# A change to a kernel

A Trainium2 kernel in raw Bass. Each change is traced through the code before it is run; then its result is given, and at the end why.

## The inputs

From the reference program:

~~~python
kernel_name = 'mk_adaln_d1_jaxref_r4_e501ff'
_drawn_inputs = setup_inputs
def setup_inputs(seed: int=0):
    np.random.seed(seed)
    _w = jnp.asarray
    def _L0_attn_setup():
        import jax, jax.numpy as jnp
        import numpy as np
        N_HEAD = 16
        key = jax.random.key(seed)
        k1, k2, k3 = jax.random.split(key, 3)
        B, T, C = (4, 512, 512)
        x = jax.random.normal(k1, (B, T, C), dtype=jnp.float32)
        W_attn = jax.random.normal(k2, (3 * C, C), dtype=jnp.float32) * 0.02
        W_proj = jax.random.normal(k3, (C, C), dtype=jnp.float32) * 0.02
        return {'x': x, 'W_attn': W_attn, 'W_proj': W_proj}
    _L0_attn_in = _L0_attn_setup()
    def _L0_ffn_setup():
        import jax, jax.numpy as jnp
        import numpy as np
        B, P = (32, 64)
        DIMS = [512, 1024, 1024, 512]
        key = jax.random.key(seed)
        ks = jax.random.split(key, 7)
        def lin(k, fan_out, fan_in):
            s = 1.0 / np.sqrt(fan_in)
            return jax.random.uniform(k, (fan_out, fan_in), jnp.float32, -s, s)
        return {'classifier_input': jax.random.normal(ks[0], (B, P, DIMS[0]), jnp.float32), 'W1': lin(ks[1], DIMS[1], DIMS[0]), 'b1': jax.random.uniform(ks[2], (DIMS[1],), jnp.float32, -0.02, 0.02), 'W2': lin(ks[3], DIMS[2], DIMS[1]), 'b2': jax.random.uniform(ks[4], (DIMS[2],), jnp.float32, -0.02, 0.02), 'W3': lin(ks[5], DIMS[3], DIMS[2]), 'b3': jax.random.uniform(ks[6], (DIMS[3],), jnp.float32, -0.02, 0.02)}
    _L0_ffn_in = _L0_ffn_setup()
    _L0_c = _w((lambda *s: np.random.randn(*s).astype(np.float32) * 0.05)(8, 512))
    _L0_wmod = _w((lambda *s: np.random.randn(*s).astype(np.float32) * 0.05)(512, 6 * 512) * 512 ** (-0.5))
    _d = {'L0_attn_x': _L0_attn_in['x'], 'L0_attn_W_attn': _L0_attn_in['W_attn'], 'L0_attn_W_proj': _L0_attn_in['W_proj'], 'L0_ffn_W1': _L0_ffn_in['W1'], 'L0_ffn_b1': _L0_ffn_in['b1'], 'L0_ffn_W2': _L0_ffn_in['W2'], 'L0_ffn_b2': _L0_ffn_in['b2'], 'L0_ffn_W3': _L0_ffn_in['W3'], 'L0_ffn_b3': _L0_ffn_in['b3'], 'L0_c': _L0_c, 'L0_wmod': _L0_wmod}
    _x0 = _d['L0_attn_x']
    _d['L0_attn_x'] = jax.random.normal(jax.random.fold_in(jax.random.key(seed), 1), (8, 512, 512), dtype=_x0.dtype)
    del _x0
    return _d
def setup_inputs(seed=0):
    import zlib
    import numpy as np
    out = dict(_drawn_inputs(seed))
    spreads = {}
    factors = {'L0_attn_W_attn': 8.0,
     'L0_attn_W_proj': 8.0,
     'L0_ffn_W1': 10.56,
     'L0_ffn_b1': 64.0,
     'L0_ffn_b2': 64.0,
     'L0_ffn_b3': 63.723,
     'L0_ffn_W2': 2.973}
    for name, (base, spread) in spreads.items():
        noise = np.random.default_rng([zlib.crc32(name.encode()), seed]).standard_normal(out[name].shape)
        drawn = base * np.exp(spread * noise) if base else spread * noise
        out[name] = jnp.asarray(drawn.astype(out[name].dtype))
    for name, factor in factors.items():
        out[name] = (out[name] * factor).astype(out[name].dtype)
    return out
~~~

## The kernel

This version passes the check below. Parts that the changes do not touch are left out, as marked.

~~~python
from contextlib import ExitStack
import concourse.bass as bass
from concourse import mybir
F32 = mybir.dt.float32
F32R = mybir.dt.float32r
F16 = mybir.dt.float16
BF16 = mybir.dt.bfloat16
ALU = mybir.AluOpType
ACT = mybir.ActivationFunctionType
AX = mybir.AxisListType
P = 128
B, T, C = 8, 512, 512
H, D = 16, 32
F = 1024
NC_ = C // P
# ... lines 16 to 27 left out
def f32(ap):
    return ap.bitcast(F32)
def wait_apart(engine, sem, value, held):
    engine.wait_ge(*held)
    engine.wait_ge(sem, value)
class Memory:
# ... lines 34 to 39 left out
    def sem(self, name):
        return self.ctx.enter_context(self.nc.semaphore(name))
# ... lines 42 to 44 left out
        mem = Memory(nc, ctx)
# ... lines 46 to 71 left out
TURN, QK, V = "turn", "qk", "v"
def qk(f):
    return [(QK, f, c) for c in range(NC_)]
# ... lines 75 to 77 left out
SEQUENCE = [(TURN, c) for c in range(NC_)] + qk(0) + qk(1) + qk(2) + qk(3) + values(0, 0) + values(0, 1) \
    + values(0, 2) + qk(4) + values(0, 3) + qk(5) + qk(6) + qk(7) \
# ... lines 80 to 92 left out
CARRIED = [[item for item, at in zip(SEQUENCE[sum(PER_SLOT):], CARRIED_AT) if at == u] for u in range(UNITS)]
assert sum(PER_SLOT) + len(CARRIED_AT) == len(SEQUENCE)
def last_item(item):
    return item[0] == TURN or item[-1] == (NC_ - 1 if item[0] == QK else 1)
# ... lines 97 to 102 left out
def unit_of(item):
    return item if item[0] == TURN else item[:-1]
# ... lines 105 to 107 left out
def layer_program(nc, mem, x, wqkv_t, c_t, wmod, ident, mod_cols, attn_dram, gate_dram, y_dram, y2_dram, x2_dram,
# ... lines 109 to 141 left out
            sign = gmem.sb("gate_sign", [B, 2, C])
            gates = gmem.sb("gates", [B, 2, C])
        stack.append(amem.sb("stack3", [P, 2, 4, T], F32R))
        v = amem.sb("v_parts", [P, NT, H, VW], BF16)
        with ExitStack() as rows_ctx:
            mod_rows = Memory(nc, rows_ctx).sb("mod_rows", [B, 2, 2, C])
        prob = amem.sb("prob", [P, UNITS, 512])
        with ExitStack() as wm_ctx:
            wm = Memory(nc, wm_ctx).sb("wmod_sb", [P, 2, NC_, C])
        prob_hi = amem.sb("prob_hi", [P, 2, UNITS, 512], F16)
        prob_lo = amem.sb("prob_lo", [P, 2, UNITS, 512], F16)
        o_sum = amem.sb("o_sum", [P, 2, NT, 2, D])
        o_rcp = amem.sb("o_rcp", [P, 2, NT, 2, 1])
        o = amem.sb("o_rows", [P, 2, NT, P])
        score_bank, key_bank, lin_bank = amem.banks("score", 2), amem.banks("key_score", 2), amem.banks("lin", 2)
        o_bank, turn_bank = amem.banks("o_bank", 1)[0], amem.banks("turn", 1)[0]
    c_in, gates_out = mem.sem("c_in"), mem.sem("gates_out")
    raw_in = [mem.sem(f"raw_in{k}") for k in range(len(W_ORDER))]
    wm_in = [mem.sem(f"wm_in{j}") for j in range(2)]
    pool_step, exp_done, silu_step, mod_mm, mod_row, mod_turned, mod_taken, gate_row, gate_step, w_hi, w_lo = (
        mem.sem(n) for n in ("pool_step", "exp_done", "silu_step", "mod_mm", "mod_row", "mod_turned", "mod_taken",
                             "gate_row", "gate_step", "w_hi", "w_lo"))
    wm_gate_in = mem.sem("wm_gate_in")
# ... lines 165 to 171 stand in the diff
    score_done, score_taken, max_hi, turn_done, turn_taken = (
        mem.sem(n) for n in ("score_done", "score_taken", "max_hi", "turn_done", "turn_taken"))
    max_in = [mem.sem(f"max_in{p}") for p in range(PAIRS)]
    key_done, prob_ready, lo_dve, lo_pool, pv_done, o_taken, o_scaled, consts, ones_ready = (
        mem.sem(n) for n in ("key_done", "prob_ready", "lo_dve", "lo_pool", "pv_done", "o_taken", "o_scaled",
                             "consts", "ones_ready"))
    o_out = [mem.sem(f"o_out{g}") for g in range(2)]
    LIN_CREDITS, SCORE_CREDITS, KEY_CREDITS, PV_CREDITS, SCALED_CREDITS, V_CREDITS = 2, 2, 2, 4, 2, 2
    O_CREDITS = 1
    STACK_DMAS = 3 * 4
    MOD_STEPS, GATE_STEPS = 2, 8
    WARM_UP = 16
    V_UNITS = 2 * NT
    def lin_no(n, unit):
        return LIN * n + ORDER.index(unit)
    def w_block(tile, k):
        return tile[:, :, W_ORDER[k]:W_ORDER[k] + W_BLOCK]
    def w_part(part, k):
        first = W_ORDER[k]
        if first < 2 * C:
            return wqk[:, part, :, first:first + W_BLOCK]
        return wv[:, part, :, first - 2 * C:first - 2 * C + W_BLOCK]
    def w_ready(f):
        at = (f % 2) * C + f // 2 * P
        return 1 + max(k for k, first in enumerate(W_ORDER) if first <= at < first + W_BLOCK)
    def load_mod(engine, i):
        column, half = MOD_LOADS[i]
        dst, arrived = (wm[:, half], wm_in[half]) if i < 4 else (wm_gate[:], wm_gate_in)
# ... lines 200 to 203 left out
    def turn_bank_of(n, c):
        return score_bank[c - 2] if n == 0 and c >= 2 else lin_bank_of((TURN, c))
    def full_of(n, c):
        return o[:, c - 2].rearrange("p t n -> p (t n)") if n == 0 and c >= 2 else full[:, c % 2, :]
# ... lines 208 to 251 left out
    class Released:
        def query_key_weights(self, engine):
            engine.wait_ge(lin_done, lin_no(B - 1, (QK, 2 * GROUPS - 1)) + 1)
        def unit_reached(self, engine, p, u):
            if p < PAIRS:
                engine.wait_ge(score_done, unit_no(B - 1, p, u) + 1)
            elif p < PAIRS + 2:
                engine.wait_ge(key_done, unit_no(B - 1, p - 2, u) + 1)
        def projections(self, engine):
            engine.wait_ge(lin_done, LIN * B)
        def projections_taken(self, engine):
            engine.wait_ge(lin_taken, LIN_CREDITS + LIN * B)
# ... lines 264 to 268 left out
        def key_scores(self, engine, pair):
            engine.wait_ge(key_done, unit_no(B - 1, pair, UNITS))
# ... lines 271 to 292 left out
    with nc.Block() as block:
        @block.sync
        def _(sp):
            def load_x(n):
                for t in range(NT):
                    sp.dma_start(xt[:, t, :], x[n, t * P:(t + 1) * P, :]).then_inc(x_in[t], 16)
            def load_stack(n, g):
                sp.wait_ge(lin_taken, LIN_CREDITS + lin_no(n, (QK, 2 * g + 1)) + 1)
                if n == 0 and g == 0:
                    sp.sem_inc(stack_in[0], 16 * STACK_DMAS)
                    for j in range(4):
                        for block_row in range(3):
                            load_rows(g, block_row, j, first_stack_in[j])
                    return
                if n == 0 and g == 3:
                    sp.wait_ge(gates_out, 16)
                for block_row in range(3):
                    for j in range(4):
                        load_rows(g, block_row, j, stack_in[g])
            def load_rows(g, block_row, j, arrived):
                q_part, k_part = ((0, 0), (1, 0), (0, 1))[block_row]
                src = f32(qk_parts[32 * j:32 * j + 32, g % 2, :, :, :]).rearrange("p s l n -> p (s l) n")
                step = 2 + k_part - q_part
                sp.dma_start(f32(stack[g][32 * block_row:32 * block_row + 32, :, j, :]),
                             src[:, q_part:q_part + step + 1:step, :]).then_inc(arrived, 16)
            def after_item(n, item):
                if item[0] == QK and item[1] % 2 and last_item(item):
                    load_stack(n, item[1] // 2)
# ... lines 321 to 326 stand in the diff
            for half in range(2):
                sp.wait_ge(mod_mm, half + 1)
                load_mod(sp, 2 + half)
            load_mod(sp, 4)
            for item in before_first():
                after_item(0, item)
            def slot(b, p, first, more):
                if first and p == 0:
                    wait_apart(sp, lin_done, lin_no(b, (TURN, NC_ - 1)) + 1, (o_out[0], 16))
                    load_x(b + 1)
                if p == NEXT_FROM + 1 and b + 2 < B:
                    wait_apart(sp, lin_done, lin_no(b + 1, (TURN, NC_ - 1)) + 1, (o_out[0], 16))
                    load_x(b + 2)
                for u in range(UNITS):
                    if first and (p, u) == (3, 0):
                        sp.wait_ge(gate_step, GATE_STEPS)
                        sp.dma_start(gate_dram.rearrange("b (g n) -> b g n", g=2), gates[:]).then_inc(gates_out, 16)
                    for n, item in work(b, p, u, more):
                        after_item(n, item)
                    done = behind(b, p, 4, first)
                    if u == store_unit(b, p) and done and done[1] % 2:
                        g = done[1] // 2
                        wait_apart(sp, o_scaled, SCALED_CREDITS + PAIRS * done[0] + done[1] + 1, (o_out[0], 16))
# ... lines 350 to 363 left out
        def _(pool):
# ... lines 365 to 367 left out
            nc.gpsimd.memset(mask_qk[:], 0.0).then_inc(pool_step, 1)
            nc.gpsimd.memset(mask_kq[:], 0.0).then_inc(pool_step, 1)
            pool.wait_ge(consts, 1)
            pool.wait_ge(pool_step, 4)
            for m in (ident, ident_bf):
                nc.gpsimd.affine_select(out=m[:], in_=m[:], compare_op=ALU.not_equal, fill=1.0, base=0,
                                        pattern=[[-1, P]], channel_multiplier=1).then_inc(pool_step, 1)
            nc.gpsimd.affine_select(out=mask_qk[:], in_=mask_qk[:], compare_op=ALU.is_ge, fill=MASKED, base=0,
                                    pattern=[[-1, P]], channel_multiplier=1).then_inc(pool_step, 1)
            nc.gpsimd.affine_select(out=mask_kq[:], in_=mask_kq[:], compare_op=ALU.is_ge, fill=MASKED, base=0,
                                    pattern=[[1, P]], channel_multiplier=-1).then_inc(pool_step, 1)
            pool.sem_inc(lo_pool, len(LO_ON_POOL))
            pool.sem_inc(o_scaled, SCALED_CREDITS)
            def ones(g):
                pool.wait_ge(ones_ready, g + 1)
                nc.gpsimd.memset(f32(stack[g][3 * D:3 * D + 2, 1, :, :]), 1.0).then_inc(ones_ready, 1)
            def inverse_deviation(n):
                pool.wait_ge(var_ready, n + 1)
                nc.gpsimd.tensor_tensor(rstd[:], var_eps[:], minus_half[:], ALU.pow).then_inc(rstd_ready, 1)
            nc.gpsimd.memset(v[:, :, :, 3 * D:VW], 1.0).then_inc(ones_ready, 1)
            ones(0)
            pool.wait_ge(ones_ready, 2)
            inverse_deviation(0)
# ... lines 391 to 396 stand in the diff
                if item[0] != V or not last_item(item):
                    return
                g, t = item[1:3]
                hs = slice(g * H // 2, (g + 1) * H // 2)
                rest = full[:, ORDER.index((V, g, t)) % 2, 0:C // 2].rearrange("p (h d) -> p h d", d=D)
                pool.wait_ge(v_mid_ready, v_no(n, g, t) + 1)
                nc.gpsimd.tensor_tensor(v[:, t, hs, 0:D], rest, v[:, t, hs, 2 * D:3 * D], ALU.subtract)\
# ... lines 404 to 409 stand in the diff
            pool.wait_ge(ones_ready, 3)
            def values_until(p):
                return V_CREDITS + sum(item[0] == V and last_item(item)
                                       for item in before_first() + [i for q in range(p) for s in WORK[q] for i in s])
            def slot(b, p, first, more):
                if first and p == 1:
                    pool.wait_ge(w_lo, len(W_ORDER))
                    pool.wait_ge(v_split, values_until(1))
                    ones(2)
                    pool.wait_ge(ones_ready, 4)
                if first and p == 4:
                    pool.wait_ge(mod_mm, 6)
                    pool.wait_ge(gates_out, 16)
                    pool.wait_ge(v_split, values_until(4))
                    pool.wait_ge(lo_pool, 3 * len(LO_ON_POOL))
                    ones(3)
                    pool.wait_ge(ones_ready, 1 + GROUPS)
                for u in range(UNITS):
                    key = behind(b, p, 2, first)
                    if key and u in LO_ON_POOL:
                        pool.wait_ge(prob_ready, KEY_CREDITS + unit_no(*key, u) + 1)
                        nc.gpsimd.tensor_tensor(prob_lo[:, key[1] % 2, u, :], prob[:, u, :],
                                                prob_hi[:, key[1] % 2, u, :], ALU.subtract).then_inc(lo_pool, 1)
# ... lines 433 to 453 left out
        def _(act):
# ... lines 455 to 457 left out
            act.sem_inc(prob_ready, KEY_CREDITS)
            act.sem_inc(turn_taken, 1)
            act.sem_inc(max_in[PAIRS - 1], 32)
            def modulate(n, c):
                if c == 0:
                    act.wait_ge(mod_ready, n + 1)
                if c < 2:
                    act.wait_ge(v_split, V_CREDITS - 1 + c + V_UNITS * n)
                elif n:
                    act.wait_ge(h_low, NC_ * n + c - 1)
                nc.scalar.activation(full_of(n, c), turn_bank_of(n, c)[:], ACT.Identity,
                                     scale=mod_now[:, NC_ + c:NC_ + c + 1], bias=mod_now[:, c:c + 1])\
                    .then_inc(lin_act, 1)
            def qk_hi(f):
                nc.scalar.copy(qk_parts[:, f // 2 % 2, f % 2, 0, :], lin_bank_of((QK, f))[:]).then_inc(lin_act, 1)
            def v_high_parts(n, g, t):
# ... lines 474 to 476 left out
                nc.scalar.copy(v[:, t, hs, D:2 * D], heads(lin_bank_of((V, g, t))[:, 0:C // 2])).then_inc(lin_act, 1)
            def v_middle_parts(n, g, t):
                hs = slice(g * H // 2, (g + 1) * H // 2)
                rest = full[:, ORDER.index((V, g, t)) % 2, 0:C // 2].rearrange("p (h d) -> p h d", d=D)
                act.wait_ge(lin_taken, LIN_CREDITS + lin_no(n, (V, g, t)) + 1)
                nc.scalar.copy(v[:, t, hs, 2 * D:3 * D], rest).then_inc(v_mid_ready, 1)
            def after_item(n, item, very_first=False):
# ... lines 484 to 486 left out
                if item[0] == QK and item[1] % 2 == 0 and not (very_first and item[1] < 4):
                    g = item[1] // 2
                    act.wait_ge(stack_in[(g - 2) % GROUPS], 16 * STACK_DMAS * (n + 1 if g >= 2 else n))
                    if n == 0 and g == 2:
                        for j in range(4):
                            act.wait_ge(first_stack_in[j], 16 * 3)
                act.wait_ge(lin_done, lin_no(n, unit) + 1)
                if item[0] == TURN:
                    modulate(n, item[1])
                elif item[0] == QK:
                    qk_hi(item[1])
                else:
                    v_high_parts(n, item[1], item[2])
            def weights_high(k):
                act.wait_ge(raw_in[k], 16)
                nc.scalar.copy(w_part(0, k), w_block(raw, k)).then_inc(w_hi, 1)
            act.wait_ge(c_in, 16)
            nc.scalar.activation(silu[:], cc[:], ACT.Exp, scale=-1.0).then_inc(exp_done, 1)
            def take_row(s, j):
                act.wait_ge(mod_mm, 2 * s + j + 1)
                nc.scalar.copy(mod_rows[:, s, j], key_bank[j][0:B, :]).then_inc(mod_row, 1)
            def take_gate(g):
                act.wait_ge(mod_mm, 4 + g + 1)
                act.wait_ge(w_lo, len(W_ORDER))
# ... lines 511 to 521 stand in the diff
                    for k in range(3, len(W_ORDER)):
                        weights_high(k)
            def slot(b, p, first, more):
                if first and p == 2:
                    act.wait_ge(mod_turned, 2)
                for u in range(UNITS):
                    if first and p == 0 and u in (2, 4):
                        take_row(1, u // 2 - 1)
                    if first and (p, u) == (1, 2):
                        take_gate(0)
                        load_mod(act, 5)
                    if first and (p, u) == (2, 3):
                        take_gate(1)
                    key = behind(b, p, 2, first)
                    if key:
                        n, q = key
                        bank = key_bank[(UNITS * q + u) % 2]
                        act.wait_ge(key_done, unit_no(n, q, u) + 1)
                        if u == 0:
                            act.wait_ge(pv_done, PV_CREDITS + H * n + 2 * (q - 2) + 2)
                        nc.scalar.activation(prob_hi[:, q % 2, u, :], bank[:], ACT.Exp, scale=SOFTMAX_SCALE,
                                             bias=P_SHIFT)
                        if u in LO_ON_DVE:
                            act.wait_ge(lo_dve, len(LO_ON_DVE) * (PAIRS * n + q) + LO_ON_DVE.index(u) + 1)
# ... lines 546 to 566 left out
        def _(dve):
            dve.sem_inc(lin_taken, LIN_CREDITS)
            dve.sem_inc(v_split, V_CREDITS)
            dve.sem_inc(score_taken, SCORE_CREDITS)
            dve.sem_inc(lo_dve, len(LO_ON_DVE))
            dve.sem_inc(o_taken, O_CREDITS)
# ... lines 573 to 582 left out
            def take_mod(n):
                nc.vector.tensor_copy(mod_now[:], mod_cols[:, 0, :, n]).then_inc(mod_ready, 1)
            def normalise(n, tiles):
                dve.wait_ge(rstd_ready, n + 1)
                for t in tiles:
                    nc.vector.tensor_scalar(xt[:, t, :], xt[:, t, :], mean_var[:, t, 0:1], rstd[:, t:t + 1],
                                            ALU.subtract, ALU.mult).then_inc(x_norm, 1)
            def h_high(n, c):
                nc.vector.tensor_scalar(h[:, 0, c, :], turn_bank_of(n, c)[:], mod_now[:, NC_ + c:NC_ + c + 1],
                                        mod_now[:, c:c + 1], ALU.mult, ALU.add).then_inc(lin_taken, 1)
            def qk_lo(f):
                nc.vector.tensor_tensor(qk_parts[:, f // 2 % 2, f % 2, 1, :], lin_bank_of((QK, f))[:],
                                        f32(qk_parts[:, f // 2 % 2, f % 2, 0, :]), ALU.subtract).then_inc(lin_taken, 1)
            def heads(ap):
                return ap.rearrange("p (h d) -> p h d", d=D)
            def v_rest(n, g, t):
                hs = slice(g * H // 2, (g + 1) * H // 2)
                before = v_before(g, t)
                if before:
                    dve.wait_ge(v_split, V_CREDITS + V_UNITS * n + before)
                rest = heads(full[:, ORDER.index((V, g, t)) % 2, 0:C // 2])
                nc.vector.tensor_tensor(rest, heads(lin_bank_of((V, g, t))[:, 0:C // 2]), v[:, t, hs, D:2 * D],
                                        ALU.subtract).then_inc(lin_taken, 1)
            def after_item(n, item):
# ... lines 607 to 613 stand in the diff
                if item[0] == QK:
# ... lines 615 to 620 stand in the diff
                                        ALU.subtract).then_inc(w_lo, 1)
            def take_columns(s):
                dve.wait_ge(mod_turned, s + 1)
                at = s * 2 * NC_ * B
                made = o_bank[:, at:at + 2 * NC_ * B].rearrange("p (j b) -> p j b", b=B)
                nc.vector.tensor_copy(mod_cols[:, s, 0:NC_, :], made[:, 0:NC_]).then_inc(mod_taken, 1)
                nc.vector.tensor_scalar_add(mod_cols[:, s, NC_:2 * NC_, :], made[:, NC_:2 * NC_], 1.0)\
                    .then_inc(mod_taken, 1)
            def gate_part(g, i):
                made = 4 * g
                if i == 0:
                    dve.wait_ge(gate_row, g + 1)
                    nc.vector.tensor_scalar(sign[:, g], gates[:, g], 0.0, 0.5, ALU.is_ge, ALU.subtract)\
                        .then_inc(gate_step, 1)
                elif i == 1:
                    dve.wait_ge(gate_step, made + 1)
                    nc.vector.tensor_tensor(gates[:, g], gates[:, g], sign[:, g], ALU.mult).then_inc(gate_step, 1)
                elif i == 2:
                    dve.wait_ge(gate_step, made + 2)
                    nc.vector.tensor_scalar(gates[:, g], gates[:, g], GATE_FLOOR / 2, 4.0, ALU.max, ALU.mult)\
                        .then_inc(gate_step, 1)
                else:
                    dve.wait_ge(gate_step, made + 3)
                    nc.vector.tensor_tensor(gates[:, g], gates[:, g], sign[:, g], ALU.mult).then_inc(gate_step, 1)
            dve.wait_ge(exp_done, 1)
            nc.vector.tensor_scalar_add(silu[:], silu[:], 1.0).then_inc(silu_step, 1)
            dve.wait_ge(silu_step, 1)
            nc.vector.reciprocal(silu[:], silu[:]).then_inc(silu_step, 1)
            dve.wait_ge(silu_step, 2)
            nc.vector.tensor_tensor(silu[:], silu[:], cc[:], ALU.mult).then_inc(silu_step, 1)
# ... lines 651 to 664 stand in the diff
            def gather_output(n, q, hh):
                dve.wait_ge(pv_done, PV_CREDITS + H * n + 2 * q + hh + 1)
                if hh == 0:
                    dve.wait_ge(o_scaled, PAIRS * n + q + 1)
                parts = o_bank[:, 0:NT * VW].rearrange("p (t w) -> p t w", t=NT)
                nc.vector.tensor_reduce(o_sum[:, q % 2, :, hh, :],
                                        parts[:, :, 0:3 * D].rearrange("p t (k d) -> p t d k", k=3),
                                        axis=AX.X, op=ALU.add)
                nc.vector.reciprocal(o_rcp[:, q % 2, :, hh, :], parts[:, :, 3 * D:VW]).then_inc(o_taken, 1)
            def slot(b, p, first, more):
                for u in range(UNITS):
                    if first and p == 0 and u in (1, 3):
                        weights_low(4 + u // 2)
                    if first and (p, u) == (2, 0):
                        take_columns(1)
                    if first and p in (2, 3) and u:
                        gate_part(p - 2, u - 1)
                    turned = behind(b, p, 1, first)
                    if u == 2 and turned:
                        n, q = turned
                        dve.wait_ge(turn_done, PAIRS * n + q + 1)
                        dve.wait_ge(max_in[(q - 1) % PAIRS], 32 * (n + 1 if q else n))
                        nc.vector.tensor_scalar_mul(max_rows[:, 0, :], turn_bank[0:2 * NT, 0:P], -1.0)\
                            .then_inc(max_hi, 1)
                        dve.wait_ge(max_hi, PAIRS * n + q + 1)
                        nc.vector.scalar_tensor_tensor(
                            out=max_rows[:, 1, :], in0=turn_bank[0:2 * NT, 0:P], scalar=-1.0,
                            in1=f32(max_rows[:, 0, :]), op0=ALU.mult, op1=ALU.subtract).then_inc(turn_taken, 1)
# ... lines 693 to 707 left out
                    if key and u in LO_ON_DVE:
                        dve.wait_ge(prob_ready, KEY_CREDITS + unit_no(*key, u) + 1)
                        nc.vector.tensor_tensor(prob_lo[:, key[1] % 2, u, :], prob[:, u, :],
                                                prob_hi[:, key[1] % 2, u, :], ALU.subtract).then_inc(lo_dve, 1)
                    for n, item in work(b, p, u, more):
                        after_item(n, item)
                    stats_of = row_step(STATS_AT, SECOND_STATS_AT, b, p, u)
                    if stats_of:
                        n, t = stats_of
                        row_stats(n, (t,))
                        if t == NT - 1:
                            variance(n)
                            take_mod(n)
                    rows_of = row_step(NORM_AT, SECOND_NORM_AT, b, p, u)
                    if rows_of:
                        n, t = rows_of
                        normalise(n, (t,))
                    if not more:
                        early(p, u)
            early, mlp_rest = mlp_dve(dve)
            over_batches(dve, slot)
            mlp_rest()
        @block.tensor
        def _(pe):
            def turn(n, c):
                if c == 0:
                    pe.wait_ge(x_norm, NT * (n + 1))
                bank = turn_bank_of(n, c)
                for t in range(NT):
# ... lines 737 to 744 stand in the diff
                for k, (wl, hl) in enumerate(TERMS):
                    mm = nc.tensor.matmul(lin_bank_of((QK, f))[:], wqk[:, wl, c, at:at + P], h[:, hl, c, :],
                                          start=(c == 0 and k == 0), stop=(c == NC_ - 1 and k == 2))
                return mm
            def v_terms(n, g, t, i):
                at = g * C // 2
                if isinstance(n, int) and n == 0 and i == 0:
                    pe.wait_ge(w_lo, 1 + W_ORDER.index(2 * C + at))
                for c in (2 * i, 2 * i + 1):
                    for k, (wl, hl) in enumerate(TERMS):
                        mm = nc.tensor.matmul(lin_bank_of((V, g, t))[:, 0:C // 2], h[:, hl, c, t * P:(t + 1) * P],
                                              wv[:, wl, c, at:at + C // 2],
                                              start=(c == 0 and k == 0), stop=(c == NC_ - 1 and k == 2))
                return mm
# ... lines 759 to 764 stand in the diff
                    mm = turn(n, item[1])
                elif item[0] == QK:
                    mm = qk_terms(n, item[1], item[2])
                else:
                    mm = v_terms(n, *item[1:])
                if last_item(item):
                    mm.then_inc(lin_done, 1)
            def warm_up():
                for _ in range(WARM_UP):
                    nc.tensor.matmul(score_bank[0][:], ident_bf[:], ident_bf[:].unsqueeze(1).broadcast_to([P, NT, P]),
                                     start=True, stop=True)
            def condition_row(bank, weights):
                for c in range(NC_):
                    mm = nc.tensor.matmul(bank[0:B, :], silu[:, c, :], weights[:, c, :],
                                          start=(c == 0), stop=(c == NC_ - 1))
                mm.then_inc(mod_mm, 1)
            def mod_row_of(s, j):
                pe.wait_ge(wm_in[j], 16 * (s + 1))
                if s:
                    pe.wait_ge(mod_row, j + 1)
                condition_row(key_bank[j], wm[:, j])
            def mod_columns(s):
                for j in (SHIFT, SCALE):
                    pe.wait_ge(mod_row, 2 * s + j + 1)
                    for block in range(NC_):
                        at = ((s * 2 + j) * NC_ + block) * B
                        mm = nc.tensor.transpose(o_bank[:, at:at + B], mod_rows[:, s, j, block * P:(block + 1) * P],
                                                 ident[0:B, 0:B])
                mm.then_inc(mod_turned, 1)
            def gate_row_of(g):
                pe.wait_ge(wm_gate_in, 16 * (g + 1))
                if g == 0:
                    pe.wait_ge(mod_row, 3)
                else:
                    pe.wait_ge(mod_taken, 2 * MOD_STEPS)
                condition_row((key_bank[0], o_bank)[g], wm_gate)
            pe.sem_inc(pv_done, PV_CREDITS)
            pe.wait_ge(pool_step, 8)
            warm_up()
            pe.wait_ge(silu_step, 3)
# ... lines 805 to 811 stand in the diff
                    mod_columns(0)
            def masks(b, p, u, key):
                if p < PAIRS:
                    bank = score_bank[(UNITS * p + u) % 2]
                    pe.wait_ge(score_taken, unit_no(b, p, u) + 1)
                    nc.tensor.matmul(diagonals(bank, u, False), ident_bf[:], mask_for(mask_qk, u),
                                     start=True, stop=False, skip_group_check=True)
                if key:
                    bank = key_bank[(UNITS * key[1] + u) % 2]
                    pe.wait_ge(prob_ready, unit_no(*key, u) + 1)
                    nc.tensor.matmul(diagonals(bank, u, True), ident_bf[:], mask_for(mask_kq, u),
                                     start=True, stop=False, skip_group_check=True)
            def scores_by_query(b, p, u):
                bank = score_bank[(UNITS * p + u) % 2]
                if u == 0:
                    pe.wait_ge(stack_in[p // 2], 16 * STACK_DMAS * (b + 1))
                if b == 0 and p < 2 and u in (0, 2):
                    pe.wait_ge(first_stack_in[2 * p + u // 2], 16 * 3)
                for _, hh, t, col in (r for r in BY_QUERY if r[0] == u):
                    head, n = 2 * p + hh, P * (t + 1)
                    rows = stack[head // 4][0:3 * D, :, head % 4, :]
                    mm = nc.tensor.matmul(bank[:, col:col + n], rows[:, 0, t * P:(t + 1) * P], rows[:, 1, 0:n],
                                          start=False, stop=True,
                                          skip_group_check=True)
# ... lines 836 to 865 left out
            def slot(b, p, first, more):
# ... lines 867 to 873 left out
                for u in range(UNITS):
# ... lines 875 to 898 left out
                    turns = [item for n, item in items if item[0] == TURN]
# ... lines 900 to 969 left out
def mlp(nc, mem, x, attn_dram, gate_dram, y_dram, y2_dram, x2_dram, wproj_t, w1_t, w2_t, w3_t, b1_c, b2_c, b3, ident,
        mod_cols, out, stats, mean_var, var_eps, rstd, minus_half, b1_cols, b2_cols, shift, released):
    middle_ctx, contract_ctx = ExitStack(), ExitStack()
    with middle_ctx:
        mmem = Memory(nc, middle_ctx)
        w2_pairs = {s: twins(mmem, f"w2_{s}", [P, 2, 4, 512]) for s in (1, 5, 2, 0, 4, 3, 6)}
        w2_whole, w2 = ({s: pair[i] for s, pair in w2_pairs.items()} for i in range(2))
# ... lines 977 to 983 left out
    with contract_ctx:
# ... lines 985 to 991 left out
        w3_whole, w3 = ({s: pair[i] for s, pair in w3_pairs.items()} for i in range(2))
# ... lines 993 to 999 left out
    w1_whole, w1 = zip(*(twins(mem, f"w1_{s}", [P, 2, 2, 512]) for s in range(STEPS)))
# ... lines 1001 to 1014 left out
    ring_whole, ring = zip(*(twins(mem, f"op{i}", [P, 2, 4, HB]) for i in range(3)))
# ... lines 1016 to 1019 left out
    late_whole, late = zip(first_op, second_op, third_op, fourth_op, fifth_op, sixth_op, seventh_op)
# ... lines 1021 to 1024 left out
    const_in, gb_in = mem.sem("const_in"), mem.sem("gb_in")
    at_in = mem.sem("at_in")
    proj_in = [mem.sem(f"proj_in{i}") for i in range(2)]
    w1_in = [mem.sem(f"w1_in{i}") for i in range(4)]
    w2_in = [mem.sem(f"w2_in{i}") for i in range(5)]
    w3_in = [mem.sem(f"w3_in{i}") for i in range(4)]
    ga_in = [mem.sem(f"ga_in{i}") for i in range(2)]
    x_in = [mem.sem(f"res_in{i}") for i in range(2)]
    x2_out = [mem.sem(f"x2_out{i}") for i in range(2)]
    blk_in = [mem.sem(f"blk_in{i}") for i in range(4)]
    y_out = [mem.sem(f"y_out{i}") for i in range(4)]
    y2_out = [mem.sem(f"y2_out{i}") for i in range(STEPS)]
    late_in = [mem.sem(f"late_in{i}") for i in range(STEPS)]
    xs_in, xs_out = mem.sem("xs_in"), mem.sem("xs_out")
    x2_in = [mem.sem(f"x2_in{i}") for i in range(2)]
    gate_in = [mem.sem(f"gate_in{i}") for i in range(2)]
    out_done = [mem.sem(f"out_done{i}") for i in range(2)]
    (w_sum, w_hi, w_ready, att_hi, att_lo, proj_taken, x2_ready, aggr_done, var_ready, rstd_ready, x_norm, rows_act,
     gb_b3_ready, xs_ready, minus_mean, aux_done, op_hi, op_ready, op_sum, prod_done, p1_done, post_done, relu_done, g_done,
     add_done, y_sum, consts) = (mem.sem(n) for n in (
# ... lines 1045 to 1091 left out
    def sync_side(sp):
# ... lines 1093 to 1117 left out
        def load_block(n, i):
# ... lines 1119 to 1125 left out
            elif i >= 2:
# ... lines 1127 to 1140 left out
        def load_late(n, s):
# ... lines 1142 to 1144 left out
            elif s in (0, 5):
                sp.wait_ge(op_sum, sum_no(n - 1, 3) + 1)
                sp.wait_ge(op_ready, op_no(n - 1, {0: 0, 5: 6}[s]) + 1)
            elif s == 6:
# ... lines 1149 to 1172 left out
        def early(p, u):
# ... lines 1174 to 1181 left out
            elif at < 8:
                load_proj(at - 4)
            elif at < 12:
# ... lines 1185 to 1187 left out
            elif at == 12:
                released.query_key_parts(sp)
                load_ga(0)
            elif at < 15:
                load_w1(0, at - 13)
            elif at < 19:
                load_at_tile(1, at - 15)
            elif at == 19:
                load_ga(1)
            elif at < 26:
# ... lines 1198 to 1203 left out
            elif at < 30:
                load_x_tile(1, at - 26)
            elif at == 30:
# ... lines 1207 to 1354 left out
    def act_side(act):
# ... lines 1356 to 1378 left out
        def hi(n, s):
# ... lines 1380 to 1383 left out
            elif s in RAW_OPS:
# ... lines 1385 to 1388 left out
            elif s in TEMP_OPS:
# ... lines 1390 to 1396 left out
        def first_product(n):
            for half in halves(n):
# ... lines 1399 to 1401 left out
                elif half == 0 and n > B:
                    act.wait_ge(y2_out[5], 16 * min(n - B, B))
                    act.wait_ge(y_sum, 4 * min(n - B, B) - 2)
                elif half == 0 and n:
                    act.wait_ge(y_out[C22], 16 * n)
                nc.scalar.copy(part(p1, n, half), bank_of(n, 0, half)[:]).then_inc(p1_done, 1)
        def relu(n, i):
            bias = (b1_cols, b2_cols)[layer(n)]
            for m in range(4):
                here = made[i][:, m // 2, m % 2 * HB:m % 2 * HB + HB]
                src = here
                if i == C11:
# ... lines 1414 to 1418 left out
                    elif m == 0 and n:
                        act.wait_ge(y_out[C11], 16 * n)
                    src = acc["a"][m // 2][:, m % 2 * HB:m % 2 * HB + HB]
                elif m % 2 == 0:
# ... lines 1423 to 1438 left out
        def w2_hi(s):
            for half in range(2):
# ... lines 1441 to 1446 left out
                elif s == 0:
                    act.wait_ge(w_sum, SUMS_W1 + 4)
                elif s == 1:
                    act.wait_ge(w_sum, SUMS_W2)
                elif s == 2:
                    act.wait_ge(w_ready, W_NO[(MIDDLE, 4, 1)] + 1)
                elif s == 3:
                    act.wait_ge(w2_in[4], 16)
                elif s == 6:
                    act.wait_ge(prod_done, done_no(B - 1, 5, 1) + 1)
                    src = w2_whole[5][:, 0, c]
                elif s == 5:
# ... lines 1459 to 1579 left out
    def dve_side(dve):
        def turned_lo(k, c):
            dve.wait_ge(att_hi, NC_ * k + c + 1)
            nc.vector.tensor_tensor(turned[:, 1, c, :], aux_bank[AUX_NO[(TURNED, k, c)] % 2][:],
                                    f32(turned[:, 0, c, :]), ALU.subtract).then_inc(att_lo, 1)
# ... lines 1585 to 1612 left out
        def first_op_sum(n):
# ... lines 1614 to 1617 left out
            nc.vector.tensor_tensor(temp_view(n, 0), block(n, 1), block(n, 0), ALU.subtract).then_inc(op_sum, 1)
        def second_op_sum(n):
# ... lines 1620 to 1622 left out
            nc.vector.tensor_tensor(op_whole(n, 1), block(n, 3), temp_view(n, 0), ALU.subtract).then_inc(op_sum, 1)
        def sixth_op_sum(n):
# ... lines 1625 to 1628 left out
            nc.vector.tensor_tensor(temp_view(n, 1), op_whole(n, 1), block(n, 2), ALU.subtract).then_inc(op_sum, 1)
        def third_op_sum(n):
            ring_wait(dve, n, 2)
            nc.vector.tensor_tensor(op_whole(n, 2), block(n, 3), block(n, 1), ALU.subtract).then_inc(op_sum, 1)
        def late_sums(n, which):
            k = n - B
            if which == 0:
# ... lines 1636 to 1638 left out
                nc.vector.tensor_tensor(s3[:], c11[:], u2[:], ALU.subtract).then_inc(y_sum, 1)
                dve.wait_ge(y_sum, 4 * k + 1)
                nc.vector.tensor_tensor(u2[:], u2[:], p1[:], ALU.add).then_inc(y_sum, 1)
            else:
# ... lines 1643 to 1645 left out
                nc.vector.tensor_tensor(s2[:], u2[:], c11[:], ALU.subtract).then_inc(y_sum, 1)
# ... lines 1647 to 1649 left out
                nc.vector.tensor_tensor(s4[:], u3[:], s2[:], ALU.subtract).then_inc(y_sum, 1)
# ... lines 1651 to 1659 left out
        def lo(n, s):
            whole_value = op_whole(n, s)
            if layer(n) < CONTRACT:
                if s in RAW_OPS:
                    whole_value = block(n, RAW_OPS[s])
                elif s in TEMP_OPS:
                    whole_value = temp_view(n, TEMP_OPS[s])
            dve.wait_ge(op_hi, op_no(n, s) + 1)
            nc.vector.tensor_tensor(op(n, s)[:, 1], whole_value, f32(op(n, s)[:, 0]), ALU.subtract)\
                .then_inc(op_ready, 1)
        def buffer_free(n, i):
            if n >= CONTRACT * B + 2:
                dve.wait_ge(add_done, 4 * (n - 2 - CONTRACT * B) + RELU_ORDER.index(i) + 1)
            elif n > B:
# ... lines 1674 to 1680 left out
            elif n:
# ... lines 1682 to 1704 left out
        def make_c21(n):
            for half in halves(n):
                dve.wait_ge(prod_done, done_no(n, 5, half) + 1)
                dve.wait_ge(post_done, post_no(n, Y22, half) + 1)
                nc.vector.tensor_tensor(part(u3, n, half), part(u3, n, half), bank_of(n, 5, half)[:], ALU.subtract)\
# ... lines 1710 to 1715 left out
        def proj_lo(half):
            c = 2 * half
            dve.wait_ge(w_hi, W_NO[("proj", half)] + 1)
            nc.vector.tensor_tensor(wproj[:, 1, c:c + 2], wproj_whole[:, 1, c:c + 2], f32(wproj[:, 0, c:c + 2]),
                                    ALU.subtract).then_inc(w_ready, 1)
        def w1_lo(s):
            dve.wait_ge(w_hi, W_NO[(EXPAND, s)] + 1)
            nc.vector.tensor_tensor(w1[s][:, 1], w1_whole[s][:, 1], f32(w1[s][:, 0]), ALU.subtract)\
                .then_inc(w_ready, 1)
        def w1_sum(step):
            a11, a12, a22, a21 = w1_whole[0][:, 1], w1_whole[2][:, 0], w1_whole[5][:, 1], w1_whole[3][:, 1]
            if step == 0:
# ... lines 1728 to 1730 left out
                nc.vector.tensor_tensor(w1_whole[2][:, 1], a11, a12, ALU.subtract).then_inc(w_sum, 1)
            elif step == 1:
# ... lines 1733 to 1735 left out
            elif step == 2:
                dve.wait_ge(w_sum, 2)
                nc.vector.tensor_tensor(w1_whole[1][:, 1], w1_whole[4][:, 1], a11, ALU.subtract).then_inc(w_sum, 1)
            else:
# ... lines 1740 to 1742 left out
                nc.vector.tensor_tensor(w1_whole[6][:, 1], a21, w1_whole[1][:, 1], ALU.subtract).then_inc(w_sum, 1)
        def w2_sum(step, parts=(0, 1)):
# ... lines 1745 to 1755 left out
            elif step == 1:
                dve.wait_ge(w2_in[0], 16)
                dve.wait_ge(w_sum, SUMS_W1 + 2)
                for c in (0, 2):
                    nc.vector.tensor_tensor(s2w[:, c:c + 2], s1[:, c:c + 2], a11[:, c:c + 2], ALU.subtract)\
                        .then_inc(w_sum, 1)
            elif step == 2:
                dve.wait_ge(x2_out[(B - 1) % 2], 16 * (B // 2))
                dve.wait_ge(x_norm, NT * B)
                for c in [2 * half for half in parts]:
                    nc.vector.tensor_tensor(s3w[:, c:c + 2], a11[:, c:c + 2], a21[:, c:c + 2], ALU.subtract)\
                        .then_inc(w_sum, 1)
            else:
# ... lines 1769 to 1771 left out
                for c in [2 * half for half in parts]:
                    nc.vector.tensor_tensor(s4w[:, c:c + 2], a12[:, c:c + 2], s2w[:, c:c + 2], ALU.subtract)\
                        .then_inc(w_sum, 1)
        def w3_sum(step):
# ... lines 1776 to 1778 left out
            if step == 0:
# ... lines 1780 to 1782 left out
                nc.vector.tensor_tensor(t1, w3_raw, b11, ALU.subtract).then_inc(w_sum, 1)
                dve.wait_ge(w3_in[3], 16)
                nc.vector.tensor_tensor(t3, b22, w3_raw, ALU.subtract).then_inc(w_sum, 1)
                dve.wait_ge(w_sum, SUMS_W2 + 1)
                nc.vector.tensor_tensor(t2, b22, t1, ALU.subtract).then_inc(w_sum, 1)
            else:
# ... lines 1789 to 1791 left out
                nc.vector.tensor_tensor(t4, t2, b21, ALU.subtract).then_inc(w_sum, 1)
        def w2_lo(s, parts=(0, 1)):
            for half in parts:
# ... lines 1795 to 1797 left out
                nc.vector.tensor_tensor(w2[s][:, 1, c], value, f32(w2[s][:, 0, c]), ALU.subtract)\
                    .then_inc(w_ready, 1)
        def w3_lo(s):
            dve.wait_ge(w_hi, W_NO[(CONTRACT, s)] + 1)
            nc.vector.tensor_tensor(w3[s][:, 1], w3_whole[s][:, 1], f32(w3[s][:, 0]), ALU.subtract)\
# ... lines 1803 to 2036 left out
    def pe_side(pe):
# ... lines 2038 to 2080 left out
        def sum_free(n, s, half):
            if s == 0 and n:
                if layer(n) < CONTRACT:
                    pe.wait_ge(relu_done, relu_no(n - 1, C11, 2 * half + 1) + 1)
                elif n < CONTRACT * B + 2:
# ... lines 2086 to 2088 left out
            if s in (1, 2) and n:
# ... lines 2090 to 2092 left out
                elif n < CONTRACT * B + 2:
# ... lines 2094 to 2180 left out
~~~

## The check

Each version is built for the chip and then run in the instruction-level simulator with its race detector on. The run must end, and the outputs must be finite and agree with the reference within bounds. A version can fail by a data race, a semaphore race, a deadlock, NaN or inf, wrong values, a read of memory that it has not written, or a refusal by the build. The simulator fills memory that was never written with NaN and refuses most reads of bytes that still belong to an earlier tile.

## Change 1, to the kernel above

~~~diff
--- before.py
+++ after.py
@@ -165,7 +165,8 @@
     x_in = [mem.sem(f"x_in{t}") for t in range(NT)]
     aggr_done, var_ready, rstd_ready, x_norm, mod_ready = (
         mem.sem(n) for n in ("aggr_done", "var_ready", "rstd_ready", "x_norm", "mod_ready"))
-    lin_done, lin_act, lin_taken, h_low = (mem.sem(n) for n in ("lin_done", "lin_act", "lin_taken", "h_low"))
+    lin_done, lin_act, lin_taken, h_low, first_low = (
+        mem.sem(n) for n in ("lin_done", "lin_act", "lin_taken", "h_low", "first_low"))
     v_mid_ready, v_split = (mem.sem(n) for n in ("v_mid_ready", "v_split"))
     stack_in = [mem.sem(f"stack_in{g}") for g in range(GROUPS)]
     first_stack_in = [mem.sem(f"first_stack_in{j}") for j in range(4)]
@@ -321,6 +322,7 @@
             for g in range(2):
                 sp.sem_inc(o_out[g], 16)
             load_x(0)
+            sp.wait_ge(wm_in[1], 16)
             for k, first in enumerate(W_ORDER):
                 sp.dma_start(w_block(raw, k), wqkv_t.rearrange("(c p) n -> p c n", p=P)[:, :, first:first + W_BLOCK])\
                     .then_inc(raw_in[k], 16)
@@ -391,6 +393,10 @@
             def low_part(n, item):
                 if item[0] == TURN:
                     c = item[1]
+                    if n == 0 and c % 2:
+                        return
+                    if n == 0:
+                        pool.wait_ge(lin_act, lin_no(n, item) + 1)
                     pool.wait_ge(lin_taken, LIN_CREDITS + lin_no(n, item) + 1)
                     nc.gpsimd.tensor_tensor(h[:, 1, c, :], full_of(n, c), f32(h[:, 0, c, :]), ALU.subtract)\
                         .then_inc(h_low, 1)
@@ -404,6 +410,9 @@
                     .then_inc(v_split, 1)
             for item in before_first():
                 low_part(0, item)
+            pool.wait_ge(h_low, NC_ // 2)
+            pool.wait_ge(first_low, NC_ // 2)
+            pool.sem_inc(h_low, NC_ // 2)
             pool.wait_ge(h_low, NC_)
             pool.wait_ge(v_split, V_CREDITS + sum(item[0] == V and last_item(item) for item in before_first()))
             ones(1)
@@ -511,11 +520,9 @@
                 nc.scalar.copy(gates[:, g], (key_bank[0], o_bank)[g][0:B, :]).then_inc(gate_row, 1)
             for j in range(2):
                 take_row(0, j)
-            weights_high(0)
+                weights_high(j)
             for item in before_first():
                 after_item(0, item, very_first=True)
-                if item == (TURN, 1):
-                    weights_high(1)
                 if item == (TURN, NC_ - 1):
                     weights_high(2)
                 if item == (QK, 1, NC_ - 1):
@@ -607,7 +614,11 @@
                 if not last_item(item):
                     return
                 if item[0] == TURN:
-                    dve.wait_ge(lin_act, lin_no(n, item) + 1)
+                    if n:
+                        dve.wait_ge(lin_act, lin_no(n, item) + 1)
+                    else:
+                        dve.wait_ge(mod_ready, 1)
+                        dve.wait_ge(lin_done, lin_no(n, item) + 1)
                     h_high(n, item[1])
                     return
                 dve.wait_ge(lin_act, lin_no(n, unit_of(item)) + 1)
@@ -615,6 +626,11 @@
                     qk_lo(item[1])
                 else:
                     v_rest(n, item[1], item[2])
+            def first_low_part(c):
+                dve.wait_ge(lin_act, lin_no(0, (TURN, c)) + 1)
+                dve.wait_ge(lin_taken, LIN_CREDITS + lin_no(0, (TURN, c)) + 1)
+                nc.vector.tensor_tensor(h[:, 1, c, :], full_of(0, c), f32(h[:, 0, c, :]), ALU.subtract)\
+                    .then_inc(first_low, 1)
             def weights_low(k):
                 dve.wait_ge(w_hi, k + 1)
                 nc.vector.tensor_tensor(w_part(1, k), w_block(raw, k), f32(w_part(0, k)),
@@ -651,14 +667,16 @@
             row_stats(0, range(NT))
             variance(0)
             normalise(0, range(NT))
+            weights_low(0)
             take_columns(0)
             dve.wait_ge(mod_taken, 2)
             take_mod(0)
-            weights_low(0)
             for item in before_first():
                 after_item(0, item)
                 if item == (TURN, 1):
                     weights_low(1)
+                if item[0] == TURN and item[1] % 2:
+                    first_low_part(item[1])
                 if item == (QK, 1, NC_ - 1):
                     weights_low(2)
             weights_low(3)
@@ -737,8 +755,10 @@
                     mm = nc.tensor.transpose(bank[:, t * P:(t + 1) * P], xt[:, t, c * P:(c + 1) * P], ident[:])
                 return mm
             def qk_terms(n, f, c):
-                if f == 0:
+                if f == 0 and n:
                     pe.wait_ge(h_low, NC_ * n + c + 1)
+                elif f == 0:
+                    pe.wait_ge((h_low, first_low)[c % 2], c // 2 + 1)
                 if isinstance(n, int) and n == 0 and c == 0:
                     pe.wait_ge(w_lo, w_ready(f))
                 at = (f % 2) * C + (f // 2) * P
@@ -759,6 +779,7 @@
             def do_item(n, item):
                 if n == 0 and item in (qk(0)[0], qk(1)[0]):
                     pe.wait_ge(lin_taken, LIN_CREDITS + item[1] + 1)
+                    pe.wait_ge(lin_act, item[1] + 1)
                 elif (item[0] == TURN or item[-1] == 0) and not (n == 0 and item[0] == TURN):
                     pe.wait_ge(lin_taken, lin_no(n, unit_of(item)) + 1)
                 if item[0] == TURN:
@@ -805,7 +826,7 @@
             for j in (SHIFT, SCALE):
                 mod_row_of(0, j)
             first_items = before_first()
-            first_items[NC_:3 * NC_] = [item for pair in zip(qk(0), qk(1)) for item in pair]
+            first_items[NC_:3 * NC_] = [(QK, f, c) for half in ((0,), (1,), (2, 3)) for f in (0, 1) for c in half]
             for item in first_items:
                 do_item(0, item)
                 if item == (TURN, 1):
~~~

### Trace

1. Hunks in diff order.
- H1: new semaphore `first_low`.
- H2: SP waits `wm_in[1] >= 16` between `load_x(0)` and the `raw` loads.
- H3: Pool `low_part` skips batch 0 odd c; for c = 0, 2 it adds a `lin_act` wait.
- H4: Pool waits `h_low >= 2` and `first_low >= 2`, then does `sem_inc(h_low, 2)`.
- H5: ACT order becomes take_row(0,0), weights_high(0), take_row(0,1), weights_high(1).
- H6: DVE `h_high` for n = 0 waits `mod_ready >= 1` and `lin_done`, no longer `lin_act`. It reads `turn_bank_of(0, c)` in PSUM.
- H7: new `first_low_part(c)` writes `h[:, 1, c]` from `full_of(0, c)` and `h[:, 0, c]`.
- H8: `weights_low(0)` moves before `take_columns(0)`; `first_low_part` follows c = 1, 3.
- H9: PE `qk_terms` for n = 0, f = 0 waits `h_low` or `first_low`.
- H10: PE adds a `lin_act` wait before qk(0)[0] and qk(1)[0].
- H11: new order of the first eight QK items.

2. H6, the dropped wait. Who reads the turn bank of batch 0?
- ACT: `nc.scalar.activation(full_of(n, c), turn_bank_of(n, c)[:], ...)`, after `act.wait_ge(lin_done, lin_no(n, unit) + 1)`, and for c = 0 after `mod_ready >= 1`.
- DVE: `tensor_scalar(h[:, 0, c, :], turn_bank_of(n, c)[:], ...)`.
- Both read the whole bank on all 128 partitions. The banks are `lin_bank_of((TURN, c))` for c = 0, 1 and `score_bank[0]`, `score_bank[1]` for c = 2, 3.
- Before the change DVE waited `lin_act >= c + 1`, so its read followed ACT's.

3. Trip c = 0 (`SEQUENCE` starts with the turns, so lin_no = 0).
- ACT waits `lin_done >= 1` and `mod_ready >= 1`. It also waits `v_split >= 2 - 1 + 0 = 1`, which `dve.sem_inc(v_split, V_CREDITS)` met at the start.
- DVE waits `mod_ready >= 1` and `lin_done >= 1`.
- Both are released by the completion of `take_mod(0)`.
- Does another line order the two? DVE's earlier waits are `w_hi >= 1`, `mod_turned >= 1` and `mod_taken >= 2`. All concern ACT work before `modulate(0, 0)`.
- ACT's printed waits before `modulate(0, 0)` name no `lin_taken`. Lines 484 to 486 are left out and unchanged by the diff.
- An ACT wait on `lin_taken` for this same item would have deadlocked the old version, where `h_high` waited for `modulate`. No such wait exists for this item.
- The two reads of one bank are unordered.

4. Trips c = 1 to 3.
- c = 1: DVE waits `lin_done >= 2` only; ACT waits `lin_done >= 2` and `v_split >= 2`. Unordered as well.
- `first_low_part(1)` then waits `lin_act >= 2`, which covers ACT's c = 0, 1 only.
- c = 2: DVE reads `score_bank[0]` after `lin_done >= 3`, and ACT's read of it raises `lin_act` to 3, which DVE does not wait for. c = 3 is the same on `score_bank[1]`.
- The Trainium skill's page "PSUM — Partial Sum Buffer" states that any two engines on one bank and quadrant at the same time raise `PSUM_COLLISION`. It includes a ScalarE read against a VectorE read, and says colliding readers mostly get wrong data.
- Finding: a PSUM bank conflict between ACT and DVE on each of the four turn banks of batch 0.

5. H6, the other operands. `mod_now` is written by `take_mod(0)` on DVE itself, and `mod_ready >= 1` covers that read-after-write. The PE transposes are covered by `lin_done >= c + 1`. Neither operand adds a fault.

6. H3, H7. `lin_taken` no longer implies `lin_act` for n = 0.
- Pool now waits `lin_act >= c + 1` and `lin_taken >= 2 + c + 1`, so `full_of(0, c)` and `h[:, 0, c]` are both written before it reads them.
- `first_low_part(1)` waits `lin_act >= 2` and `lin_taken >= 4`; c = 3 waits 4 and 6. The second wait covers DVE's own `h_high`.
- `full_of(0, 1)` is `full[:, 1]` and `full_of(0, 3)` is `o[:, 1]`. Both inputs are SBUF from partition 0, so they start in one quadrant.
- The next DVE writer of `full` is `v_rest`, after waits on `lin_act` that follow PE's QK items, and those follow `first_low`. That read is ordered before the overwrite.

7. H4, H9, the `h_low` count.
- Pool raises it to 1 (c = 0) and 2 (c = 2). PE waits `h_low >= 1` for c = 0, `first_low >= 1` for c = 1, `h_low >= 2` for c = 2 and `first_low >= 2` for c = 3. Each value matches its producer.
- The `sem_inc` by 2 follows `pool.wait_ge(h_low, 2)`, so it cannot meet PE's waits early. The count reaches 4, and batch 1's `NC_ * 1 + 0 + 1 = 5` agrees with the old constants.
- ACT's `h_low` wait sits under `elif n`, so batch 0 does not use it.

8. H10, bank reuse. qk(0)[0] waits `lin_taken >= 3` and `lin_act >= 1`; qk(1)[0] waits 4 and 2. PE overwrites each lin bank only after both readers of turn 0 or turn 1 have finished. `lin_bank_of` is left out. These waits guard the overwrite and leave the two reads unordered.

9. H11. The order is (0,0), (1,0), (0,1), (1,1), (0,2), (0,3), (1,2), (1,3).
- Each f keeps c ascending, with `start` on c = 0 and `stop` on c = 3.
- f = 1 has no `h_low` wait, but (0, c) precedes (1, c) on PE for every c.
- `lin_done` rises at (0,3) and then (1,3), matching `ORDER`.

10. H2, H5, H8, a cycle?
- `raw_in[k]` needs `wm_in[1]`. The first `load_mod` calls are left out. SP's printed `load_mod(sp, 2 + half)` calls come later and serve the second round, so the first 16 must come from elsewhere.
- weights_high(0) needs `raw_in[0]`; take_row(0,1) needs `mod_mm >= 2`, which needs only `wm_in` and `silu_step`.
- `weights_low(0)` waits `w_hi >= 1`, which ACT gives after take_row(0,0). `normalise(0)` comes before it, so `x_norm` is not held back.
- PE then runs turns 0 and 1, then `mod_columns(0)` after `mod_row >= 2`. DVE runs `take_columns(0)` and `take_mod(0)`.
- ACT's weights_high(1) needs only `raw_in[1]`, and `w_hi` still counts 0, 1, 2 in order. The printed waits form no cycle.

11. Weighing. The counts of `h_low` and `first_low`, the SBUF hand-overs and the new orders all close on quoted waits. The one open fault is in steps 3 and 4: `modulate(0, c)` and `h_high(0, c)` read the same PSUM bank with no semaphore path between them. The missing order holds on every schedule and is first met at c = 0, right after `take_mod(0)`. A pass would need the check to let two unordered reads of one bank through; whether it does, the Trainium skill does not say. The forecast is a failure by data race, as a PSUM bank conflict.

Verdict before the run: it fails with a data race (chance of passing: 17 in 100).

### Result

The version failed with a data race.

~~~text
PsumBankConflict: PSUM bank conflict (core 0): DVE READ(lin0) and the earlier Activation READ(lin0) both use PSUM bank 4, partitions 0-31, and nothing orders them: the earlier instruction is Activation instruction #9 and engine DVE is only synchronized with Activation instructions through #7.
Prior Instruction I-2385 : ACT Activation wait:S[v_split]>=1 out=[dt.float32@full_set:[[1024, 128], [1, 512]]] in=[dt.float32@lin0_set:[[512, 128], [1, 512]], dt.float32@mod_now_set:[[8, 128], [1, 1]], dt.float32@mod_now_set+4:[[8, 128], [1, 1]], 0] func=ActivationFunctionType.Identity  update:S[lin_act]++1
Current Instruction I-5707 : DVE TensorScalarPtr wait:S[lin_done]>=1 out=[dt.float32r@h_parts_set:[[4096, 128], [1, 512]]] in=[dt.float32@lin0_set:[[512, 128], [1, 512]], dt.float32@mod_now_set+4:[[8, 128], [1, 1]], dt.float32@mod_now_set:[[8, 128], [1, 1]]] op0=AluOpType.mult reverse0=False op1=AluOpType.add reverse1=False apply_transpose=False is_tensor_scalar_addr=False is_scalar_tensor_tensor=False is_tensor_tensor_scan=False negate_second_output=False  update:S[lin_taken]++1
~~~

## Trying a fix

Steps 3 and 4 found it: Activation I-2385 and DVE I-5707 both read lin0 in bank 4, with DVE synchronized only through Activation #7, not #9. A repair must order both reads on all four turn banks; a wait in `modulate` keeps DVE's early start.

~~~diff
--- before.py
+++ after.py
@@ -475,4 +475,6 @@
                 elif n:
                     act.wait_ge(h_low, NC_ * n + c - 1)
+                if n == 0:
+                    act.wait_ge(lin_taken, LIN_CREDITS + lin_no(n, (TURN, c)) + 1)
                 nc.scalar.activation(full_of(n, c), turn_bank_of(n, c)[:], ACT.Identity,
                                      scale=mod_now[:, NC_ + c:NC_ + c + 1], bias=mod_now[:, c:c + 1])\
~~~

For batch 0, `modulate` now waits for `lin_taken` 3 to 6, raised by `h_high` on the same bank, so all four pairs of reads are ordered. The new risk is a cycle. `h_high` no longer waits for `lin_act`, `first_low_part(1)` needs only turns 0 and 1, and `weights_low(1)` needs `weights_high(1)`, which ACT issues earlier, so the printed waits close none. A second fault hidden behind the first, in left-out lines, remains possible. Chance of passing: 83 in 100.

The patched version passed the check.

The run confirms that the wait on `lin_taken` in `modulate` ends the conflict and that its counts close no cycle; the patched version was not run on a chip. The patch cures the fault. It keeps every line of change 1 and makes ACT's read of each turn bank in batch 0 follow DVE's. A wait on `lin_act` before `h_high` would order the reads too, but it puts back the wait that change 1 dropped.

## Why change 1 failed

The deciding rule comes from the Trainium skill, "PSUM — Partial Sum Buffer": two engines may not use one bank and quadrant at once, reads against reads included. Before the change, `dve.wait_ge(lin_act, lin_no(n, item) + 1)` protected these reads. By that page, a chip on which the reads overlap raises `PSUM_COLLISION`, status 1004, and colliding readers mostly get wrong data (not run on a chip).

The trace in hindsight. Step 3 decided it, and step 4 supplied the bank rule. Three details are wrong. Step 3 says the DVE waits it lists all concern ACT work, while `mod_taken` counts DVE's own `take_columns(0)`, and the list omits `exp_done`, `silu_step` and `rstd_ready`. Step 4 says that DVE waits for `lin_done >= 2` only at c = 1, while `h_high` waits for `mod_ready >= 1` there as well; that wait is already met and orders nothing against ACT's read. Step 10 says `mod_mm >= 2` needs only `wm_in` and `silu_step`, while PE also waits `pool_step >= 8` first.

The result settles the doubt of step 11: the check refuses two unordered reads of one bank. Step 3 rested partly on left-out ACT lines, and the message confirms its conclusion. The failing run stopped at c = 0, so the conflicts at c = 1 to 3 were not shown; the wait in the patched version covers them. That wait is the one step 3 rules out for the old version; it is safe in the patched version because `h_high` no longer waits for `lin_act` in batch 0. Step 6 on `full[:, 1]` rested on the left-out `ORDER` and `values`, step 8 on the left-out `lin_bank_of`, and step 10 on the left-out first `load_mod` calls.

To carry over. When a change drops a wait between two engines, check whether both access the same PSUM bank and quadrant, even at different addresses. Two such accesses must be ordered, directly or through other semaphores, and two reads just as much as a write and a read.
